# A change to a kernel

A Trainium2 kernel in raw Bass. Each change is traced through the code before it is run; then its result is given, and at the end why.

## The inputs

From the reference program:

~~~python
kernel_name = 'mk_gnn_ffn_d1_gnn_r8_b33e7b'
~~~

The reference program's inputs, by name, type and shape:

~~~text
x: float32 [12500, 256]
src: int32 [200000]
dst: int32 [200000]
L0_gnn_W: float32 [256, 256]
L0_gnn_att_src: float32 [4, 64]
L0_gnn_att_dst: float32 [4, 64]
L0_gnn_bias: float32 [256]
L0_ffn_attention_mask: float32 [8, 1, 1, 512]
L0_ffn_wr: float32 [256, 1]
L0_ffn_br: float32 [1]
L0_ffn_w1: float32 [256, 1024]
L0_ffn_b1: float32 [1024]
L0_ffn_w2: float32 [1024, 256]
L0_ffn_b2: float32 [256]
~~~

## The kernel

This version passes the check below. Parts that the changes do not touch are left out, as marked.

~~~python
from contextlib import ExitStack
import concourse.bass as bass
from concourse import mybir
F32 = mybir.dt.float32
BF16 = mybir.dt.bfloat16
I32 = mybir.dt.int32
I16 = mybir.dt.int16
ALU = mybir.AluOpType
ACT = mybir.ActivationFunctionType
AXX = mybir.AxisListType.X
P = 128
EPS = 1e-5
SLOPE = 0.2
BLOCK = 32
SPREAD = 40.0
EXP_AND_LN = "natural_log_exp_and_others"
def sizes(n, e):
    nw = -(-n // P)
    tiles = -(-e // n) + 1
    ep = -(-(e + P * (tiles + 1)) // (P * BLOCK)) * P * BLOCK
    return nw, tiles, ep
def build(nc, x, edges, dst, W, att_src, att_dst, gbias, wr, br, w1, b1, w2, b2, out, N, E):
    D = W.shape[0]
    H, C = att_src.shape
    F = w1.shape[1]
    NW, TILES, EP = sizes(N, E)
    BATCH = 7
    PAIRS = NW // 2
    K = max(1, int(0.5 * N)) - 1
    ROW = D + H
    DC, FC = D // P, F // P
    NB = NW // BATCH
    DEEP = 4
    VK = 2 * H * 3
    EPP = EP // P
    BPP = EPP // BLOCK
    NBLK = EP // BLOCK
    FLAT = TILES * P
    MASKS = 5
    EDGE = 2
    LOW_BITS = 8
    DIGITS, LOW_DIGITS = (32 - LOW_BITS) // 2, LOW_BITS // 2
    FREED = 6
    COLS = 6
    MAIN = (TILES - 1) * P
    LAST = -(-E * (N - (NW - 1) * P) // (N * P)) + 1
    CONSTS = 3 + DIGITS
    COUNTED = 9
    LOADS = 6
    IN_BANK = 512 // P
    GROUP = 5
    assert BPP % MASKS == 0 and NW % (2 * BATCH) == 0 and (NB - 2) % DEEP == 0 and NB > DEEP and DC == 2 and TILES * VK <= 512
    PIECES = []
    at = 0
# ... lines 55 to 58 left out
    NP = len(PIECES)
    first_in_piece = {a: k for k, (a, _) in enumerate(PIECES)}
    GROUPS = -(-(TILES - 1) // FREED)
    last_in_group = {min((g + 1) * FREED, TILES) - 1 if g < GROUPS - 1 else TILES - 1: g for g in range(GROUPS)}
    with ExitStack() as ctx:
        def sb(name, shape, dt=F32):
            return ctx.enter_context(nc.sbuf_tensor(name, shape, dt))
        def ps(name, shape):
            return ctx.enter_context(nc.psum_tensor(name, shape, F32))
        def sem(name):
            return ctx.enter_context(nc.semaphore(name))
        def sem2(name):
            return [sem(f"{name}{b}") for b in range(2)]
        table = nc.dram_tensor("node_rows", (NW * P, ROW), F32).ap()
        y_dram = nc.dram_tensor("ffn_rows", (NW * P, D), F32).ap()
        dst16_dram = nc.dram_tensor("dst16", (EP,), I16).ap()
        win_dram = nc.dram_tensor("window_table", (NW, COLS), I32).ap()
# ... lines 76 to 82 left out
        w1s = sb("w1s", [P, DC, F])
        w2s = sb("w2s", [P, FC, D])
        b1s = sb("b1s", [P, FC])
        gbs = sb("gbs", [P, D])
        b2_parts = sb("b2_parts", [P, D], BF16)
# ... lines 88 to 112 left out
        xnT = sb("xnT", [P, DC, P])
        hT = sb("hT", [P, FC, P])
        yb = sb("yb", [P, 2, D])
        st6 = sb("st6", [P, 6])
# ... lines 117 to 134 left out
        BD = BATCH * D
        WIDE = ROW + H
# ... lines 137 to 139 left out
        def batch(flat, at, width):
            return flat[:, at:at + BATCH * width].rearrange("p (g c) -> p g c", g=BATCH)
        nb = [batch(rows_flat, b * BD, D) for b in range(2)]
        scratch = 2 * BD
# ... lines 144 to 159 left out
        xmask = oh_flat[:, 2 * NW * H + P:2 * NW * H + (1 + H) * P].rearrange("p (h e) -> p h e", h=H)
        assert kept + 2 * NW * H <= 2 * TILES * P and 2 * NW * H + (1 + H) * P <= EPP
        assert DEEP * BD + 2 * BATCH * WIDE <= NW * D and mask_at + BPP * (NW + 1) // 2 <= 2 * TILES * ROW
        SEARCH = 13 * NW
        dbc_flat = dbc[:, :, :].rearrange("p a e -> p (a e)").bitcast(F32)
# ... lines 165 to 171 left out
        for step, flat, at, tiles in (("sums", rows_flat, 0, (2, 5, 7, 7, 7, 6)), ("sums", oh_flat, SEARCH, (6, 6)), ("sums", dbc_flat, 0, (8,)),
                                      ("sums", parts_flat[:, :].bitcast(F32), 0, (4,)), ("sums", selfr_flat, 0, (2,)), ("rows", steps_flat, 0, (4,)),
                                      ("hidden", w1_flat, 0, (8,)), ("ffn", w2_flat, 0, (8,)), ("ffn", hT_flat, 0, (4,))):
            for count in tiles:
                free_with.append(step)
                yin.append(flat[:, at:at + count * D].rearrange("p (g c) -> p g c", g=count))
                at += count * D
        ROOMS = len(yin)
# ... lines 180 to 214 left out
        after = sb("after", [P, 4])
# ... lines 216 to 228 left out
        def sems(names):
            return [sem(n) for n in names.split()]
        dst_ld, att_ld, b2_ld, w_ld, d16_st, edge_ld, win_st, win_ld = sems(
            "dst_ld att_ld b2_ld w_ld d16_st edge_ld win_st win_ld")
# ... lines 233 to 242 left out
        (oht_ok, loc_ok, oh_ok, lk_ok, dm_ok, zs_ok, zm_ok, zl_ok, diff_ok, ex_ok, exr_ok, agg_ok, selfx_ok,
         self_ok, rden_ok, zn_ok, zb_ok, zmin_ok, zexp_ok, xa_ok, x1_ok, st_ok, mv_ok, ln_ok, rs0_ok, ve_ok, sq_ok,
         half_ok, rstd_ok, xn_ok, base_ok, wcol_ok, wt_ok, tr_ok, xnT_ok, h_ok, hT_ok, y_ok, yb_ok) = sems(
            "oht_ok loc_ok oh_ok lk_ok dm_ok zs_ok zm_ok zl_ok diff_ok ex_ok exr_ok agg_ok selfx_ok "
            "self_ok rden_ok zn_ok zb_ok zmin_ok zexp_ok xa_ok x1_ok st_ok mv_ok ln_ok rs0_ok ve_ok sq_ok "
            "half_ok rstd_ok xn_ok base_ok wcol_ok wt_ok tr_ok xnT_ok h_ok hT_ok y_ok yb_ok")
        (x_ends, x_dbc, x_row, x_oht, x_step, x_oh, x_lk, x_dm, x_diff, x_ex, x_sc,
         x_go, x_done) = sems(
# ... lines 251 to 256 left out
        def bc(v, n):
            return v.rearrange("(a n) -> a n", a=1).broadcast_to([P, n])
        def nodes(t, first, count):
            return t[bass.ds(first * P, count * P), :].rearrange("(g p) c -> p g c", p=P)
        def two_by_two(eng, turns, body, last_peeled=False, first_peeled=1):
            for i in range(first_peeled):
                for b in range(2):
                    body(2 * i + b, i, b)
            with eng.Fori(first_peeled, turns - last_peeled) as i:
                for b in range(2):
                    body(2 * i + b, i, b)
            if last_peeled:
                for b in range(2):
                    body(2 * (turns - 1) + b, turns - 1, b)
# ... lines 271 to 281 left out
        def known(n, least):
            return not isinstance(n, int) or n >= least
        def tiles_of(w):
            return LAST if isinstance(w, int) and w == NW - 1 else TILES
        def wait_apart(eng, *waits):
            waits = [(semaphore, value if isinstance(value, int) else eng.to_reg(value)) for semaphore, value in waits]
            eng.wait_ge(pool_const, CONSTS)
            for semaphore, value in waits:
                eng.wait_ge(semaphore, value)
        def entry(eng, w, k, most):
            return eng.value_load(win[0:1, bass.ds(COLS * w + k, 1)], min_val=0, max_val=most)
        def for_extra(eng, w, body):
            n = entry(eng, w, 1, EP // P)
            with eng.If(n > 0):
                before = entry(eng, w, 2, NW * EP // P)
                with eng.Fori(0, n) as j:
                    body(j, before + j)
        def in_edges(at):
            return nc.s_assert_within(at, 0, EP - P, skip_runtime_bounds_check_because="a window's tiles begin before its last edge")
        def if_exact(eng, body):
            flag = eng.value_load(exact[0:1, 0:1], min_val=0, max_val=1)
            with eng.If(flag > 0):
                with eng.Fori(0, NW) as w:
                    n = entry(eng, w, 3, EP // P)
                    before = entry(eng, w, 4, NW * EP // P)
                    with eng.If(n > 0):
                        with eng.Fori(0, n) as j:
                            body(w, j, before + j)
        block = ctx.enter_context(nc.Block())
        @block.sync
        def _(sp):
            def load_x(g, q):
                sp.dma_start(xb[q], nodes(x, g * BATCH, BATCH)).then_inc(x_ld[q], 16)
# ... lines 315 to 320 left out
            def store_rows(g, b, at=0, count=BATCH):
                wait_apart(sp, (xpc_ok, BATCH * g + at + count))
                sp.dma_start(nodes(table, g * BATCH + at, count), po[b][:, at:at + count, 0:ROW]).then_inc(tab_st[b], 16)
            def batch_io(g, t, b, r, q):
                if not isinstance(g, int) or g + DEEP < NB:
                    wait_apart(sp, (norm_ok, BATCH * (g + 1)))
                    load_x(g + DEEP, q)
                if known(g, 1):
                    store_rows(g - 1, 1 - b)
                if isinstance(g, int) and g == 1:
                    sp.wait_ge(d16_ok, 1)
                    sp.dma_start(dst16_dram.rearrange("(p e) -> p e", p=P), dst16).then_inc(d16_st, 16)
            def first_edge(w):
                return 0 if isinstance(w, int) and w == 0 else entry(sp, w, 0, EP - FLAT)
            def load_ends(w, i, b, first):
                if known(w, 2):
                    wait_apart(sp, (gath[b], 16 * (TILES - 1) * i), (gath_last[b], 16 * i), (loc_ok, w - 1))
                before = tiles_of(w) - 1
                sp.dma_start(ends[:, b, 0:before, :], edges[bass.ds(first, before * P), :].rearrange("(p t) v -> p t v", t=before)).then_inc(ld_ends[b], 16)
                with nc.allow_non_contiguous_dma("an edge to a partition"):
                    sp.dma_start(ends[:, b, before:before + 1, :], edges[bass.ds(first + before * P, P), :].rearrange("(p t) v -> p t v", t=1)).then_inc(ld_ends[b], 16)
            def load_targets(w, b, first):
                if known(w, 2):
                    wait_apart(sp, (lk_ok, w - 1))
                flat = tiles_of(w) * P
                sp.dma_start(dbc[:, b, 0:flat], dst16_dram[bass.ds(first, flat)].rearrange("(a e) -> a e", a=1).broadcast_to([P, flat])).then_inc(ld_dbc[b], 16)
# ... lines 347 to 360 left out
            def exact_loads(w, j, k):
                first = in_edges(entry(sp, w, 0, EP - FLAT) + j * P)
                wait_apart(sp, (m_done, k + 1))
                with nc.allow_non_contiguous_dma("an edge to a partition"):
                    sp.dma_start(xends[:, :], edges[bass.ds(first, P), :]).then_inc(m_ends, 16)
            if_exact(sp, exact_loads)
            def window(w, i, b):
                if not isinstance(w, int) or w + 1 < NW:
                    first = first_edge(w + 1)
                    load_targets(w + 1, 1 - b, first)
# ... lines 371 to 377 left out
                    extra_loads(w - 1)
            def extra_loads(w):
                if isinstance(w, int) and w == 0:
                    sp.wait_ge(parts_ok, 1)
                def load(j, k):
                    after = entry(sp, w, 0, EP - FLAT) + tiles_of(w) * P
                    at = in_edges(after + j * P)
                    wait_apart(sp, (x_done, k + 1))
                    with nc.allow_non_contiguous_dma("an edge to a partition"):
                        sp.dma_start(xends[:, :], edges[bass.ds(at, P), :]).then_inc(x_ends, 16)
                    sp.dma_start(xdbc[:, :], dst16_dram[bass.ds(at, P)].rearrange("(a e) -> a e", a=1).broadcast_to([P, P])).then_inc(x_dbc, 16)
                for_extra(sp, w, load)
            two_by_two(sp, PAIRS, window, last_peeled=True)
            extra_loads(NW - 1)
            def load_y(c):
                first, count, r = chunks[c]
                sp.dma_start(yin[r][:, 0:count, :], nodes(y_dram, first, count)).then_inc(y_ld[r], 16)
            def load_free(step):
                for r in range(ROOMS):
                    if free_with[r] == step:
                        load_y(r)
            sp.wait_ge(agg_ok, NW)
            sp.wait_ge(y_st[0], 16 * (PAIRS - 2))
            sp.wait_ge(y_st[1], 16 * (PAIRS - 2))
            load_free("sums")
            sp.wait_ge(wt_ok, NW)
            sp.wait_ge(base_ok, NW)
            sp.wait_ge(tr_ok, NW)
            load_free("rows")
            sp.wait_ge(h_ok, FC * NW)
            load_free("hidden")
            sp.wait_ge(y_ok, NW)
            load_free("ffn")
            sp.wait_ge(y_st[0], 16 * (PAIRS - 1))
            sp.wait_ge(y_st[1], 16 * (PAIRS - 1))
            for c, (first, count, _) in enumerate(chunks + [(NW - 2, 2, None)]):
                sp.wait_ge(out_ok, c + 1)
                sp.dma_start(nodes(out, first, count), base[:, first:first + count, :]).then_inc(out_st, 16)
                if c + ROOMS < len(chunks):
                    load_y(c + ROOMS)
            sp.wait_ge(out_st, 16 * (len(chunks) + 1))
        @block.gpsimd
        def _(pool):
            nc.gpsimd.memset(ones[:, :], 1.0).then_inc(pool_const, 1)
            nc.gpsimd.memset(minus_half[:, :], -0.5).then_inc(pool_const, 1)
            nc.gpsimd.memset(dst_all[:, EPP:EPP + 1], NW * P).then_inc(pool_const, 1)
            for place in range(DIGITS):
                nc.gpsimd.memset(powers[:, place:place + 1], float(4 ** place)).then_inc(pool_const, 1)
            steps = [0]
            def then(ins):
                steps[0] += 1
                ins.then_inc(bias_step, 1)
                pool.wait_ge(bias_step, steps[0])
            def bias_parts(bias, parted, ready):
                rest = bias
                for k in range(3):
                    then(nc.gpsimd.tensor_copy(bias_b[:, k, :], rest))
                    if k < 2:
                        then(nc.gpsimd.tensor_tensor(bias_f[1], rest, bias_b[:, k, :], ALU.subtract))
                        rest = bias_f[1]
                for k in range(3):
                    then(nc.gpsimd.tensor_scalar(bias_b[:, k, :], bias_b[:, k, :], ident[:, k:k + 1], None, ALU.mult))
                then(nc.gpsimd.tensor_tensor(parted, bias_b[:, 0, :], bias_b[:, 1, :], ALU.add))
                nc.gpsimd.tensor_tensor(parted, parted, bias_b[:, 2, :], ALU.add).then_inc(ready, 1)
            def edge_order():
                pool.wait_ge(dst_ld, 32)
                by_block = dst_all[:, 0:EPP].rearrange("p (n e) -> p n e", e=BLOCK)
                nc.gpsimd.tensor_copy(block_first, by_block[:, :, 0]).then_inc(falls_ok, 1)
                nc.gpsimd.tensor_tensor(falls, dst_all[:, 0:EPP], dst_all[:, 1:EPP + 1], ALU.subtract).then_inc(falls_ok, 1)
            def rstd_batch(g, t, b, r, q):
                if isinstance(g, int) and g == NB - 1:
                    pool.wait_ge(block_ok, 1)
                    for k in range(2):
                        pool.indirect_dma_start(out=edge_dst[0:NW, k, :], out_offset=None, in_=dst.rearrange("(n e) -> n e", e=BLOCK),
                                                in_offset=bass.IndirectOffsetOnAxis(ap=edge_block[0:NW, k:k + 1], axis=0)).then_inc(edge_ld, 16)
                wait_apart(pool, (aggr_ok, g + 1), *([(norm_ok, BATCH * (g - 1))] if known(g, 2) else []))
                nc.gpsimd.tensor_scalar(rs_b[:, b, :], mv_b[:, b, :, 1], EPS, None, ALU.add).then_inc(vareps_b, 1)
                wait_apart(pool, (vareps_b, g + 1))
                nc.gpsimd.tensor_tensor(rs_b[:, b, :], rs_b[:, b, :], minus_half[:, :], ALU.pow).then_inc(rstd_b, 1)
                if isinstance(g, int) and g == 1:
                    edge_order()
            batches(pool, rstd_batch, last_peeled=True)
# ... lines 460 to 465 left out
            def gather_row(k, arrived, started):
                with pool.If(k > 0):
                    pool.inc_swdge_sem([arrived], [16], mode="sub").then_inc(started, 1)
                with pool.If(k < 1):
                    pool.sem_inc(started, 1)
                pool.indirect_dma_start(out=xrow[:, :], out_offset=None, in_=table,
                                        in_offset=bass.IndirectOffsetOnAxis(ap=xends[:, 0:1], axis=0)).then_inc(arrived, 16)
            def exact_gather(w, j, k):
                wait_apart(pool, (m_ends, 16 * k + 16))
                gather_row(k, m_row, m_go)
            def window(w, i, b):
                if not known(w, 2):
                    pool.wait_ge(ld_ends[b], 32 * (i + 1))
                def gather(t, arrived):
                    pool.indirect_dma_start(out=rows[:, b, t, :], out_offset=None, in_=table,
                                            in_offset=bass.IndirectOffsetOnAxis(ap=ends[:, b, t, 0:1], axis=0)).then_inc(arrived, 16)
                last = tiles_of(w) - 1
                for t in range(last):
                    if known(w, 2) and t % FREED == 0:
                        wait_apart(pool, *([(ld_ends[b], 32 * (i + 1))] if t == 0 else []), (freed[t // FREED], w - 1))
                    gather(t, gath[b])
                if known(w, 2):
# ... lines 488 to 490 left out
                    with pool.If(some < 1):
                        pool.inc_swdge_sem([gath_last[b]], [16])
                else:
                    gather(last, gath_last[b])
                if isinstance(w, int) and w == 0:
                    pool.wait_ge(win_ld, 16)
                    pool.wait_ge(exact_ok, 1)
                    if_exact(pool, exact_gather)
                def extra_gather(j, k):
                    wait_apart(pool, (x_ends, 16 * k + 16))
                    gather_row(k, x_row, x_go)
                for_extra(pool, w, extra_gather)
            two_by_two(pool, PAIRS, window, last_peeled=True)
        @block.scalar
        def _(act):
# ... lines 506 to 515 left out
            act.dma_start(w2s[:, :, :], w2.rearrange("(c p) n -> p c n", p=P)).then_inc(w_ld, 16)
            with nc.allow_non_contiguous_dma("a bias by column of the hidden layer"):
                act.dma_start(b1s[:, :], b1.rearrange("(c p) -> p c", p=P)).then_inc(w_ld, 16)
            act.dma_start(wrs[:, :], bc(wr.rearrange("d o -> (d o)"), D)).then_inc(w_ld, 16)
            act.dma_start(brs[:, :], bc(br, 1)).then_inc(w_ld, 16)
            def row_copy(n, g, t, b, turn):
                act.wait_ge(xp_ok, n + 1)
                if t == 0 and known(g, 2):
                    act.wait_ge(tab_st[b], 16 * turn)
                    act.wait_ge(asd_ok, g - 1)
                nc.scalar.copy(po[b][:, t, :], ag_ps[(b + t) % 2][:, 0:WIDE]).then_inc(xpc_ok, 1)
            def batch_copies(g, turn, b, r, q):
                if isinstance(g, int) and g == 1:
                    act.wait_ge(dst_ld, 32)
                    nc.scalar.copy(dst16, dst_all[:, 0:EPP]).then_inc(d16_ok, 1)
                for t in range(BATCH):
                    n = BATCH * g + t
                    act.wait_ge(trb_ok, n + 1)
                    if known(n, 2):
                        act.wait_ge(xp_ok, n - 1)
                    nc.scalar.copy(xnT2[:, (b + t) % 2], tr2[(b + t) % 2]).then_inc(trc_ok, 1)
                    if t >= 1:
                        row_copy(n - 1, g, t - 1, b, turn)
                    elif known(g, 1):
                        row_copy(n - 1, g - 1, BATCH - 1, 1 - b, turn)
            batches(act, batch_copies)
            row_copy(NW - 1, NB - 1, BATCH - 1, 1, NB // 2 - 1)
            act.wait_ge(sdiff_ok, 1)
            nc.scalar.activation(exself[:, :, :], exself[:, :, :], ACT.Exp).then_inc(exself_ok, 1)
            act.wait_ge(win_ld, 16)
            act.wait_ge(w_ld, 16 * LOADS)
            def turn(w):
                act.wait_ge(tr_ok, w + 1)
                if known(w, 1):
                    act.wait_ge(h_ok, FC * w)
                nc.scalar.copy(xnT[:, :, :], tr2[0]).then_inc(xnT_ok, 1)
            def gelu(w):
                if known(w, 1):
                    act.wait_ge(y_ok, w)
                for m in range(FC):
                    if m % IN_BANK == 0:
                        act.wait_ge(h_ok, FC * w + m + IN_BANK)
                    nc.scalar.activation(hT[:, m, :], h_ps[:, m * P:(m + 1) * P], ACT.Gelu_apprx_tanh, bias=b1s[:, m:m + 1]).then_inc(hT_ok, 1)
                nc.scalar.preload_act_table_set(EXP_AND_LN)
            def store(w, i, b):
                act.wait_ge(y_ok, w + 1)
                if known(w, 2):
                    act.wait_ge(y_st[b], 16 * i)
                nc.scalar.copy(yb[:, b, :], y_ps[:, 0:D]).then_inc(yb_ok, 1)
                if isinstance(w, int) and w >= NW - 2:
                    return
                act.wait_ge(yb_ok, w + 1)
                act.dma_start(y_dram[bass.ds(w * P, P), :], yb[:, b, :]).then_inc(y_st[b], 16)
            def exponentials(w, b):
                act.wait_ge(diff_ok, w + 1)
                nc.scalar.activation(ex_ps[:, 0:tiles_of(w), :], diff[:, 0:tiles_of(w), :], ACT.Exp).then_inc(ex_ok, 1)
                nc.scalar.activation(rows[:, b, 0:tiles_of(w), D:ROW], diff[:, 0:tiles_of(w), :], ACT.Exp).then_inc(exr_ok, 1)
            def window(w, i, b):
                last = isinstance(w, int) and w == NW - 1
                def extra_exp(j, k):
                    act.wait_ge(x_diff, k + 1)
                    nc.scalar.activation(xrow[:, D:ROW], xdiff[:, :], ACT.Exp).then_inc(x_ex, 1)
                for_extra(act, w, extra_exp)
                if known(w, 1):
                    after_sum(w - 1, 1 - b)
                if last:
                    after_sum(w, b)
                    store(w - 3, i - 2 + b, 1 - b)
                    turn(w - 1)
                    gelu(w - 2)
                    store(w - 2, i - 1, b)
                    return
                if not isinstance(w, int) or w < NW - 2:
                    exponentials(w + 1, 1 - b)
                if known(w, 1):
                    turn(w - 1)
                if known(w, 3):
                    store(w - 3, i - 2 + b, 1 - b)
                if known(w, 2):
                    gelu(w - 2)
                if isinstance(w, int) and w == NW - 2:
                    exponentials(w + 1, 1 - b)
            def after_sum(w, b):
                act.wait_ge(zmin_ok, w + 1)
                nc.scalar.activation(zexp[:, :], zmin[:, :], ACT.Exp).then_inc(zexp_ok, 1)
                act.wait_ge(ve_ok, w + 1)
                nc.scalar.activation(lnv[:, b:b + 1], vareps[:, b:b + 1], ACT.Ln).then_inc(ln_ok, 1)
                act.wait_ge(ln_ok, w + 1)
                nc.scalar.activation(rs0[:, b:b + 1], lnv[:, b:b + 1], ACT.Exp, scale=-0.5).then_inc(rs0_ok, 1)
            nc.scalar.preload_act_table_set(EXP_AND_LN)
            exponentials(0, 0)
            two_by_two(act, PAIRS, window, last_peeled=True, first_peeled=3)
            turn(NW - 1)
            gelu(NW - 2)
            store(NW - 2, PAIRS - 1, 0)
            gelu(NW - 1)
            store(NW - 1, PAIRS - 1, 1)
        @block.tensor
        def _(pe):
            pe.sem_inc(x_done, 1)
            pe.sem_inc(m_done, 1)
            pe.wait_ge(const_ok, 1)
            nc.tensor.matmul(y_ps[:, 0:1], iota_d[0:1, :], ones[0:1, 0:1], start=True, stop=True).then_inc(col_ok, 1)
            pe.wait_ge(const_ok, COUNTED)
            pe.wait_ge(ones_bf_ok, 1)
            def project(n, parity):
                if isinstance(n, int) and n == 0:
                    pe.wait_ge(wext_ok, 1)
                pe.wait_ge(trc_ok, n + 1)
                if known(n, 2):
                    pe.wait_ge(xpc_ok, n - 1)
                for c in range(DC):
                    last = nc.tensor.matmul(ag_ps[parity % 2][:, 0:WIDE], xnT2[:, parity % 2, c, :], wext[:, c, :],
                                            start=(c == 0), stop=(c == DC - 1))
                last.then_inc(xp_ok, 1)
            def batch_products(g, turn, b, r, q):
                for t in range(BATCH):
                    n = BATCH * g + t
                    if isinstance(g, int) and n == BATCH * (NB - DEEP + 1) + BATCH // 2:
                        pe.wait_ge(earlier_ok, MASKS)
                        for m in range(0, BPP, GROUP):
                            nc.tensor.matmul(y_ps[:, 0:GROUP * (NW + 1)], ones_bf[:, :], earlier[:, m:m + GROUP, :].rearrange("p n w -> p (n w)"),
                                             start=(m == 0), stop=(m + GROUP == BPP)).then_inc(blocks_ok, 1)
                        pe.wait_ge(earlier_ok, MASKS + 1)
                        nc.tensor.matmul(lk_ps[:, 0:1], ones[:, :], broken[:, :], start=True, stop=True).then_inc(blocks_ok, 1)
                    pe.wait_ge(norm_ok, n + 1)
                    if isinstance(g, int) and n == BATCH * NB - EDGE - 1:
                        pe.wait_ge(count_ok, 1)
                        nc.tensor.matmul(lk_ps[0:NW, 2:4], below[0:NW, 0:NW], count_f[0:NW, :], start=True, stop=True).then_inc(before_ok, 1)
# ... lines 645 to 659 left out
            def exact_turn(w, j, k):
                pe.wait_ge(m_mask, k + 1)
                for h in range(H):
                    last = nc.tensor.transpose(xl_ps[:, h * P:(h + 1) * P], xmask[:, h, :], ident[:, :])
                last.then_inc(m_tr, 1)
# ... lines 665 to 668 left out
            def node_parts(w):
                return parts[:, bass.ds(w, 1), :, :].rearrange("p w v k -> p (w v k)")
            def look_up(w, b):
                pe.wait_ge(oht_ok, w + 1)
                if known(w, 1):
                    pe.wait_ge(dm_ok, w)
                before = tiles_of(w) - 1
                by_tile = oht[:, b, 0:before * P].rearrange("p (e t) -> p t e", t=before)
                for t in range(before + 1):
                    last = nc.tensor.matmul(lk_ps[:, VK * t:VK * (t + 1)], by_tile[:, t, :] if t < before else oht[:, b, before * P:(before + 1) * P], node_parts(w), start=True, stop=True)
                last.then_inc(lk_ok, 1)
            def turn(w):
                pe.wait_ge(xn_ok, w + 1)
                if known(w, 1):
                    pe.wait_ge(xnT_ok, w)
                for c in range(DC):
                    last = nc.tensor.transpose(tr2[0][:, c, :], xn[:, c * P:(c + 1) * P], ident[:, :])
                last.then_inc(tr_ok, 1)
            def hidden(w, ms=range(FC)):
                if 0 in ms:
                    pe.wait_ge(xnT_ok, w + 1)
                    if known(w, 1):
                        pe.wait_ge(hT_ok, FC * w)
                for m in ms:
                    for c in range(DC):
                        last = nc.tensor.matmul(h_ps[:, m * P:(m + 1) * P], w1s[:, c, m * P:(m + 1) * P], xnT[:, c, :],
                                                start=(c == 0), stop=(c == DC - 1))
                    last.then_inc(h_ok, 1)
            def ffn_out(w, ms=range(FC)):
                if 0 in ms and known(w, 1):
                    pe.wait_ge(yb_ok, w)
                if not isinstance(w, int):
                    pe.wait_ge(hT_ok, FC * w + FC)
                for m in ms:
                    if isinstance(w, int):
                        pe.wait_ge(hT_ok, FC * w + m + 1)
                    nc.tensor.matmul(y_ps[:, 0:D], hT[:, m, :], w2s[:, m, :], start=(m == 0), stop=False)
                if FC - 1 in ms:
                    nc.tensor.matmul(y_ps[:, 0:D], ones_bf[:, :], b2_parts[:, :], start=False, stop=True).then_inc(y_ok, 1)
            def window(w, i, b):
                if known(w, 2):
                    turn(w - 2)
                if not isinstance(w, int) or w + 1 < NW:
                    look_up(w + 1, 1 - b)
                else:
                    ffn_out(w - 3)
                pe.wait_ge(oh_ok, w + 1)
                if known(w, 2):
                    pe.wait_ge(zn_ok, w - 1)
                pe.wait_ge(exr_ok, w + 1)
                for t in range(tiles_of(w)):
                    if t in first_in_piece:
                        pe.wait_ge(scaled[first_in_piece[t]], w + 1)
                    product = nc.tensor.matmul(ag_ps[b][:, 0:ROW], oh[:, b, t, :], rows[:, b, t, :], start=(t == 0), stop=False)
                    if t in last_in_group:
                        product.then_inc(freed[last_in_group[t]], 1)
                def extra_products(j, k):
                    pe.wait_ge(x_oht, k + 1)
                    nc.tensor.matmul(xl_ps[:, 0:VK], xoht[:, :], node_parts(w), start=True, stop=True).then_inc(x_lk, 1)
                    pe.wait_ge(x_sc, k + 1)
                    nc.tensor.matmul(ag_ps[b][:, 0:ROW], xoh[:, :], xrow[:, :], start=False, stop=False).then_inc(x_done, 1)
                for_extra(pe, w, extra_products)
                pe.wait_ge(self_ok, w + 1)
                nc.tensor.matmul(ag_ps[b][:, 0:ROW], ident[:, :], selfr[:, b, :], start=False, stop=True).then_inc(agg_ok, 1)
                if known(w, 3) and not (isinstance(w, int) and w == NW - 1):
                    ffn_out(w - 3)
                if known(w, 2):
                    hidden(w - 2)
                if isinstance(w, int) and w == NW - 1:
                    turn(w - 1)
            look_up(0, 0)
            two_by_two(pe, PAIRS, window, last_peeled=True, first_peeled=2)
            turn(NW - 1)
            between = {}
            for r, part, w in ((1, hidden, NW - 2), (4, ffn_out, NW - 2), (6, hidden, NW - 1), (8, ffn_out, NW - 1)):
                between[r], between[r + 1] = (part, w, 0), (part, w, 1)
            between[0] = (ffn_out, NW - 3, 1)
            ffn_out(NW - 3, range(FC // 2))
            def total(r):
                pe.wait_ge(cnt_ok, r + 1)
                nc.tensor.matmul(lk_ps[:, 0:3], ones[:, :], cnt[:, :], start=True, stop=True).then_inc(tot_ok, 1)
            for r in range(DIGITS + 1):
                total(r)
                if r in between:
                    part, w, k = between[r]
                    part(w, range(k * FC // 2, (k + 1) * FC // 2))
            pe.wait_ge(level_ok, 1)
            undecided = pe.value_load(level[0:1, 0:1], min_val=0, max_val=1)
            with pe.If(undecided > 0):
                for r in range(DIGITS + 1, DIGITS + 1 + LOW_DIGITS + 1):
                    total(r)
                pe.wait_ge(tie_ok, 1)
                nc.tensor.matmul(lk_ps[:, 0:NW], below[:, :], tie, start=True, stop=True)
                nc.tensor.matmul(xl_ps[:, 0:NW], ones[:, :], tie, start=True, stop=True).then_inc(rank_ok, 1)
        @block.vector
        def _(dve):
            taken = [0]
            def then(ins):
                taken[0] += 1
                ins.then_inc(pre, 1)
                dve.wait_ge(pre, taken[0])
            def constants():
                dve.wait_ge(pool_const, CONSTS)
                nc.vector.tensor_tensor_scan(iota_d[:, :], ones[:, :], ones[:, :], -1.0, ALU.mult, ALU.add).then_inc(const_ok, 1)
                dve.wait_ge(const_ok, 1)
                nc.vector.tensor_scalar(base_id[:, :], iota_d[:, 0:NW + 1], float(P), None, ALU.mult).then_inc(const_ok, 1)
                dve.wait_ge(col_ok, 1)
                nc.vector.tensor_copy(node_id[:, 0:1], y_ps[:, 0:1]).then_inc(const_ok, 1)
                dve.wait_ge(const_ok, 3)
                nc.vector.tensor_scalar(ident[:, :], iota_d[:, :], node_id[:, 0:1], None, ALU.is_equal).then_inc(const_ok, 1)
                nc.vector.tensor_scalar(below[:, :], iota_d[:, :], node_id[:, 0:1], None, ALU.is_gt).then_inc(const_ok, 1)
                nc.vector.tensor_scalar(node_id[:, 1:NW], base_id[:, 1:NW], node_id[:, 0:1], None, ALU.add).then_inc(const_ok, 1)
                nc.vector.tensor_scalar(wv[0:NW, 0, 0:1], node_id[0:NW, 0:1], float(P), None, ALU.mult).then_inc(const_ok, 1)
                nc.vector.tensor_scalar(wv[0:NW, 0, 1:2], node_id[0:NW, 0:1], float(P), float(P), ALU.mult, ALU.add).then_inc(const_ok, 1)
                nc.vector.tensor_scalar(fewer[:, :], node_id[:, 0:1], float(NW - 1), float((TILES - LAST) * P), ALU.is_ge, ALU.mult).then_inc(const_ok, 1)
                dve.wait_ge(const_ok, COUNTED)
            def attention_columns():
                dve.wait_ge(att_ld, 16 * 3)
                for n in range(2 * DC):
                    last = nc.vector.tensor_tensor(wext_mul[n][:, :], wext[:, n % DC, 0:D], att_b[n // DC], ALU.mult)
                last.then_inc(wext_mul_ok, 1)
                dve.wait_ge(wext_mul_ok, 1)
                for n in range(2 * DC):
                    k = ROW - H + n // DC * H
                    last = nc.vector.tensor_reduce(wext[:, n % DC, k:k + H], wext_mul[n][:, :].rearrange("p (h c) -> p h c", h=H), AXX, ALU.add)
                last.then_inc(wext_ok, 1)
            def norm(g, b, q):
                dve.wait_ge(rstd_b, g + 1)
                if known(g, 2):
                    dve.wait_ge(trb_ok, BATCH * (g - 1))
                for t in range(BATCH):
                    nc.vector.tensor_scalar(nb[b][:, t, :], xb[q][:, t, :], mv_b[:, b, t, 0:1], rs_b[:, b, t:t + 1], ALU.subtract, ALU.mult).then_inc(norm_ok, 1)
            def keep_asd(g, b):
                dve.wait_ge(xpc_ok, BATCH * (g + 1))
                nc.vector.tensor_copy(asd[:, bass.ds(g * BATCH, BATCH), :], po[b][:, :, D:WIDE]).then_inc(asd_ok, 1)
            def batch_stats(g, turn, b, r, q):
                wait_apart(dve, (x_ld[q], 16 * (r + 1)), *([(aggr_ok, g)] if known(g, 1) else []))
                for t in range(BATCH):
                    last = nc.vector.bn_stats(st_b[:, t, :], xb[q][:, t, :])
# ... lines 808 to 811 left out
                last.then_inc(aggr_ok, 1)
                if isinstance(g, int) and g == 0:
                    attention_columns()
                    norm(0, 0, 0)
                if known(g, 2):
                    norm(g - 1, 1 - b, (q - 1) % DEEP)
                    keep_asd(g - 2, b)
                if isinstance(g, int):
                    for m in {NB - DEEP: [0, 1, 2], NB - DEEP + 1: [3, 4]}.get(g, []):
                        mask(m)
# ... lines 822 to 827 left out
            def mask(m):
                if m == 0:
                    dve.wait_ge(falls_ok, 2)
                n = BPP // MASKS
                nc.vector.tensor_tensor(earlier[:, m * n:(m + 1) * n, :], block_first[:, m * n:(m + 1) * n].unsqueeze(2).broadcast_to([P, n, NW + 1]),
                                        base_id[:, :].unsqueeze(1).broadcast_to([P, n, NW + 1]), ALU.is_lt).then_inc(earlier_ok, 1)
            def window_blocks():
                dve.wait_ge(blocks_ok, BPP // GROUP)
                then(nc.vector.tensor_reduce(counted[:, :], y_ps[:, 0:GROUP * (NW + 1)].rearrange("p (n w) -> p w n", n=GROUP), AXX, ALU.add))
                for k in range(2):
                    then(nc.vector.tensor_tensor_reduce(own_block[0:NW, :], counted[0:NW, k:k + NW], ident[0:NW, 0:NW], 1.0, 0.0, ALU.mult, ALU.add, wv[0:NW, 1, k:k + 1]))
                then(nc.vector.tensor_scalar(wv[0:NW, 1, :], wv[0:NW, 1, :], -1.0, 0.0, ALU.add, ALU.max))
                nc.vector.tensor_copy(edge_block[0:NW, :], wv[0:NW, 1, :]).then_inc(block_ok, 1)
# ... lines 841 to 909 left out
            def flat(a):
                return a.rearrange("p w h -> p (w h)")
            then(nc.vector.tensor_tensor(sz[:, :, :], asd[:, :, 0:H], dm[:, :, 0:H], ALU.add))
            then(nc.vector.tensor_tensor(sm[:, :, :], dm[:, :, H:2 * H], dm[:, :, 0:H], ALU.add))
# ... lines 914 to 927 left out
            def one_hots_turned(w, i, b):
                n = tiles_of(w)
                flat = n * P
                dve.wait_ge(ld_dbc[b], 16 * (i + 1))
                nc.vector.tensor_scalar(oht[:, b, 0:flat], dbc[:, b, 0:flat], node_id[:, bass.ds(w, 1)], None, ALU.is_equal).then_inc(oht_ok, 1)
                dve.wait_ge(ld_ends[b], 32 * (i + 1))
                if known(w, 1):
                    dve.wait_ge(oh_ok, w)
                nc.vector.tensor_scalar(dloc[:, 0:n], ends[:, b, 0:n, 1], base_id[:, bass.ds(w, 1)], None, ALU.subtract).then_inc(loc_ok, 1)
            def one_hots(w, b):
                dve.wait_ge(loc_ok, w + 1)
                n = tiles_of(w)
                nc.vector.tensor_tensor(oh[:, b, 0:n, :], iota_ps.unsqueeze(1).broadcast_to([P, n, P]),
                                        dloc[:, 0:n].unsqueeze(2).broadcast_to([P, n, P]), ALU.is_equal).then_inc(oh_ok, 1)
            def edge_sums(w):
                dve.wait_ge(lk_ok, w + 1)
                n = tiles_of(w)
                nc.vector.tensor_reduce(edge_dm[:, 0:n, :].rearrange("p t h -> p (t h)"), lk_ps[:, 0:n * VK].rearrange("p (v k) -> p v k", k=3), AXX, ALU.add).then_inc(dm_ok, 1)
            def exponents(w, i, b):
                n = tiles_of(w)
                def flat(a):
                    return a[:, 0:n, :].rearrange("p t h -> p (t h)")
                dve.wait_ge(dm_ok, w + 1)
                dve.wait_ge(gath[b], 16 * ((TILES - 1) * i + n - 1))
                dve.wait_ge(gath_last[b], 16 * (i + 1))
                nc.vector.tensor_tensor(zz[:, 0:n, :], rows[:, b, 0:n, D:ROW], edge_dm[:, 0:n, 0:H], ALU.add).then_inc(zs_ok, 1)
                dve.wait_ge(zs_ok, w + 1)
                nc.vector.scalar_tensor_tensor(out=flat(zl), in0=flat(zz), scalar=SLOPE, in1=flat(zz), op0=ALU.mult, op1=ALU.max).then_inc(zl_ok, 1)
                dve.wait_ge(zl_ok, w + 1)
                nc.vector.tensor_tensor(zc[:, 0:n, :], zl[:, 0:n, :], edge_dm[:, 0:n, H:2 * H], ALU.min).then_inc(zm_ok, 1)
                dve.wait_ge(zm_ok, w + 1)
                if known(w, 1):
                    dve.wait_ge(exr_ok, w)
                nc.vector.tensor_tensor(diff[:, 0:n, :], zc[:, 0:n, :], edge_dm[:, 0:n, H:2 * H], ALU.subtract).then_inc(diff_ok, 1)
            def weigh(w, i, b):
                dve.wait_ge(ex_ok, w + 1)
                for k, (a, most) in enumerate(PIECES):
                    m = min(most, tiles_of(w) - a)
                    if m <= 0:
                        break
                    v = rows[:, b, a:a + m, 0:D].rearrange("p t (h c) -> p t h c", h=H)
                    e = ex_ps[:, a:a + m, :].unsqueeze(3).broadcast_to([P, m, H, C])
                    nc.vector.tensor_tensor(v, v, e, ALU.mult).then_inc(scaled[k], 1)
            def weigh_self(w, i, b):
                dve.wait_ge(ld_self[b], 16 * (i + 1))
                e = exself[:, bass.ds(w, 1), :].rearrange("p w h -> p (w h)")
                v = selfr[:, b, 0:D].rearrange("p (h c) -> p h c", h=H)
                nc.vector.tensor_tensor(v, v, e.unsqueeze(2).broadcast_to([P, H, C]), ALU.mult).then_inc(selfx_ok, 1)
                nc.vector.tensor_copy(selfr[:, b, D:ROW], e).then_inc(self_ok, 1)
# ... lines 977 to 999 left out
            def residual(w, i, b):
                dve.wait_ge(agg_ok, w + 1)
                nc.vector.reciprocal(rden[:, :], ag_ps[b][:, D:ROW]).then_inc(rden_ok, 1)
                dve.wait_ge(rden_ok, w + 1)
                nc.vector.tensor_tensor(zag[:, :].rearrange("p (h c) -> p h c", h=H), ag_ps[b][:, 0:D].rearrange("p (h c) -> p h c", h=H),
                                        rden[:, :].unsqueeze(2).broadcast_to([P, H, C]), ALU.mult).then_inc(zn_ok, 1)
                dve.wait_ge(zn_ok, w + 1)
                nc.vector.tensor_tensor(zag[:, :], zag[:, :], gbs[:, :], ALU.add).then_inc(zb_ok, 1)
                dve.wait_ge(zb_ok, w + 1)
                nc.vector.tensor_scalar(zmin[:, :], zag[:, :], 0.0, None, ALU.min).then_inc(zmin_ok, 1)
                dve.wait_ge(ld_x, 16 * (i + 1))
                x1 = base[:, bass.ds(w, 1), :].rearrange("p w c -> p (w c)")
                nc.vector.scalar_tensor_tensor(out=zag[:, :], in0=zag[:, :], scalar=0.0, in1=x1, op0=ALU.max, op1=ALU.add).then_inc(xa_ok, 1)
                dve.wait_ge(xa_ok, w + 1)
                dve.wait_ge(zexp_ok, w + 1)
                nc.vector.scalar_tensor_tensor(out=x1, in0=zexp[:, :], scalar=-1.0, in1=zag[:, :], op0=ALU.add, op1=ALU.add).then_inc(x1_ok, 1)
                wait_apart(dve, (x1_ok, w + 1))
                nc.vector.bn_stats(st6[:, :], x1).then_inc(st_ok, 1)
                wait_apart(dve, (st_ok, w + 1))
                nc.vector.bn_aggr(mv[:, b, :], st6[:, :]).then_inc(mv_ok, 1)
                dve.wait_ge(mv_ok, w + 1)
                nc.vector.tensor_scalar(vareps[:, b:b + 1], mv[:, b, 1:2], EPS, None, ALU.add).then_inc(ve_ok, 1)
            def route(w, b):
                dve.wait_ge(rs0_ok, w + 1)
                nc.vector.scalar_tensor_tensor(out=sq[:, :], in0=rs0[:, b:b + 1], scalar=rs0[:, b:b + 1], in1=vareps[:, b:b + 1], op0=ALU.mult, op1=ALU.mult).then_inc(sq_ok, 1)
                dve.wait_ge(sq_ok, w + 1)
                nc.vector.tensor_scalar(half[:, :], sq[:, :], -0.5, 1.5, ALU.mult, ALU.add).then_inc(half_ok, 1)
                dve.wait_ge(half_ok, w + 1)
                nc.vector.tensor_tensor(rstd[:, :], rs0[:, b:b + 1], half[:, :], ALU.mult).then_inc(rstd_ok, 1)
                dve.wait_ge(rstd_ok, w + 1)
                if known(w, 1):
                    dve.wait_ge(tr_ok, w)
                x1 = base[:, bass.ds(w, 1), :].rearrange("p w c -> p (w c)")
                nc.vector.tensor_scalar(xn[:, :], x1, mv[:, b, 0:1], rstd[:, 0:1], ALU.subtract, ALU.mult).then_inc(xn_ok, 1)
                dve.wait_ge(xn_ok, w + 1)
                nc.vector.tensor_tensor(x1, x1, xn[:, :], ALU.add).then_inc(base_ok, 1)
                nc.vector.tensor_tensor_reduce(junk[:, :], xn[:, :], wrs[:, :], 1.0, 0.0, ALU.mult, ALU.add, wcol[:, b:b + 1]).then_inc(wcol_ok, 1)
                dve.wait_ge(wcol_ok, w + 1)
                nc.vector.tensor_copy(wt[:, bass.ds(w, 1)], wcol[:, b:b + 1]).then_inc(wt_ok, 1)
            def window(w, i, b):
                more = not isinstance(w, int) or w + 1 < NW
                if not isinstance(w, int) or w < NW - 1:
                    edge_sums(w)
                if more:
                    one_hots_turned(w + 1, i + b, 1 - b)
                if not isinstance(w, int) or w < NW - 1:
                    exponents(w, i, b)
                weigh(w, i, b)
                weigh_self(w, i, b)
                for_extra(dve, w, lambda j, k: extra_tile(w, k))
                if known(w, 1):
                    residual(w - 1, i - 1 + b, 1 - b)
                if more:
                    one_hots(w + 1, 1 - b)
                if isinstance(w, int) and w == NW - 2:
                    edge_sums(NW - 1)
                    exponents(NW - 1, PAIRS - 1, 1)
                if not more:
                    residual(w, i, b)
                if known(w, 1):
                    route(w - 1, 1 - b)
            then(nc.vector.tensor_copy(iota_ps, iota_d[:, :]))
            one_hots_turned(0, 0, 0)
            one_hots(0, 0)
            two_by_two(dve, PAIRS, window, last_peeled=True)
            then(nc.vector.tensor_scalar(valid, node_id[:, :], float(N), None, ALU.is_lt))
            then(nc.vector.memset(kth[:, :], float(K)))
            then(nc.vector.memset(cnt[:, :], 0.0))
            route(NW - 1, 1)
            dve.wait_ge(wt_ok, NW)
            dve.wait_ge(base_ok, NW)
            then(nc.vector.tensor_scalar(wt[:, :], wt[:, :], brs[:, 0:1], None, ALU.add))
            bits = wt[:, :].bitcast(I32)
            then(nc.vector.tensor_scalar(sgn, bits, 31, None, ALU.arith_shift_right))
            then(nc.vector.tensor_scalar(sgn, sgn, -2 ** 31, None, ALU.bitwise_or))
            then(nc.vector.tensor_tensor(key, bits, sgn, ALU.bitwise_xor))
            then(nc.vector.tensor_scalar(sgn, key, LOW_BITS, 2 ** (32 - LOW_BITS) - 1, ALU.logical_shift_right, ALU.bitwise_and))
            then(nc.vector.tensor_copy(khi, sgn))
            then(nc.vector.scalar_tensor_tensor(out=khi, in0=khi, scalar=1.0, in1=valid, op0=ALU.add, op1=ALU.mult))
            then(nc.vector.tensor_scalar(khi, khi, -1.0, None, ALU.add))
            rounds = [0]
            def totals():
                rounds[0] += 1
                dve.wait_ge(tot_ok, rounds[0])
            def search(keys, digits):
                then(nc.vector.tensor_scalar(thr[:, :], iota_d[:, 0:4], float(4 ** (digits - 1)), None, ALU.mult))
                for place in range(digits - 1, -1, -1):
                    for j in range(3):
                        last = nc.vector.tensor_scalar(marks[j], keys, thr[:, j + 1:j + 2], 0.0, ALU.is_ge, ALU.add, accum_out=cnt[:, j:j + 1])
                    last.then_inc(cnt_ok, 1)
                    then(nc.vector.tensor_scalar(after[:, :], iota_d[:, 0:4], 4.0 ** (place - 1) if place else 0.0, thr[:, 0:1], ALU.mult, ALU.add))
                    totals()
                    then(nc.vector.tensor_scalar(got[:, :], lk_ps[:, 0:3], kth[:, 0:1], 0.0, ALU.is_ge, ALU.add, accum_out=nge[:, :]))
                    then(nc.vector.scalar_tensor_tensor(out=thr[:, :], in0=powers[:, place:place + 1].broadcast_to([P, 4]), scalar=nge[:, 0:1], in1=after[:, :], op0=ALU.mult, op1=ALU.add))
                then(nc.vector.tensor_copy(cur[:, :], thr[:, 0:1]))
            def take_above(keys):
                nc.vector.tensor_scalar(above, keys, cur[:, 0:1], 0.0, ALU.is_gt, ALU.add, accum_out=cnt[:, 0:1])
                nc.vector.tensor_scalar(tie, keys, cur[:, 0:1], 0.0, ALU.is_ge, ALU.add, accum_out=cnt[:, 1:2]).then_inc(cnt_ok, 1)
                totals()
# ... lines 1099 to 1125 left out
            for c, (first, count, r) in enumerate(chunks + [(NW - 2, 2, None)]):
                if r is None:
                    dve.wait_ge(yb_ok, NW)
                else:
                    dve.wait_ge(y_ld[r], 16 * (c // ROOMS + 1))
                held = yb if r is None else yin[r]
                for t in range(count):
                    w = first + t
                    last = nc.vector.scalar_tensor_tensor(out=base[:, w, :], in0=held[:, t, :], scalar=coef[:, w:w + 1], in1=base[:, w, :], op0=ALU.mult, op1=ALU.add)
                last.then_inc(out_ok, 1)
def kernel(**inputs):
# ... lines 1137 to 1147 left out
    ins = {k: nc.dram_tensor(f"in_{k}", a.shape, my.dt.from_np(a.dtype), kind="ExternalInput").ap() for k, a in arrays.items()}
    out = nc.dram_tensor("out", arrays["x"].shape, F32, kind="ExternalOutput").ap()
# ... lines 1150 to 1152 left out
    r = run(nc, [{f"in_{k}": a for k, a in arrays.items()}], core_ids=[0])
    return r.results[0]["out"][:n]
~~~

## The check

Each version is built for the chip and then run in the instruction-level simulator with its race detector on. The run must end, and the outputs must be finite and agree with the reference within bounds. A version can fail by a data race, a semaphore race, a deadlock, NaN or inf, wrong values, a read of memory that it has not written, or a refusal by the build. The simulator fills memory that was never written with NaN and refuses most reads of bytes that still belong to an earlier tile.

## Change 1, to the kernel above

~~~diff
--- before.py
+++ after.py
@@ -404,15 +404,17 @@
             sp.wait_ge(base_ok, NW)
             sp.wait_ge(tr_ok, NW)
             load_free("rows")
-            sp.wait_ge(h_ok, FC * NW)
-            load_free("hidden")
-            sp.wait_ge(y_ok, NW)
-            load_free("ffn")
             sp.wait_ge(y_st[0], 16 * (PAIRS - 1))
             sp.wait_ge(y_st[1], 16 * (PAIRS - 1))
             for c, (first, count, _) in enumerate(chunks + [(NW - 2, 2, None)]):
                 sp.wait_ge(out_ok, c + 1)
                 sp.dma_start(nodes(out, first, count), base[:, first:first + count, :]).then_inc(out_st, 16)
+                if c == 1:
+                    sp.wait_ge(h_ok, FC * NW)
+                    load_free("hidden")
+                if c == 3:
+                    sp.wait_ge(y_ok, NW)
+                    load_free("ffn")
                 if c + ROOMS < len(chunks):
                     load_y(c + ROOMS)
             sp.wait_ge(out_st, 16 * (len(chunks) + 1))
@@ -556,7 +558,8 @@
                     if m % IN_BANK == 0:
                         act.wait_ge(h_ok, FC * w + m + IN_BANK)
                     nc.scalar.activation(hT[:, m, :], h_ps[:, m * P:(m + 1) * P], ACT.Gelu_apprx_tanh, bias=b1s[:, m:m + 1]).then_inc(hT_ok, 1)
-                nc.scalar.preload_act_table_set(EXP_AND_LN)
+                if not isinstance(w, int) or w < NW - 4:
+                    nc.scalar.preload_act_table_set(EXP_AND_LN)
             def store(w, i, b):
                 act.wait_ge(y_ok, w + 1)
                 if known(w, 2):
@@ -580,21 +583,27 @@
                     after_sum(w - 1, 1 - b)
                 if last:
                     after_sum(w, b)
+                    store(w - 4, i - 2, b - 1)
+                    gelu(w - 3)
                     store(w - 3, i - 2 + b, 1 - b)
                     turn(w - 1)
                     gelu(w - 2)
                     store(w - 2, i - 1, b)
+                    gelu(w - 1)
+                    turn(w)
+                    store(w - 1, i, 1 - b)
+                    gelu(w)
+                    store(w, i, b)
                     return
-                if not isinstance(w, int) or w < NW - 2:
-                    exponentials(w + 1, 1 - b)
+                exponentials(w + 1, 1 - b)
                 if known(w, 1):
                     turn(w - 1)
+                if isinstance(w, int) and w == NW - 2:
+                    return
                 if known(w, 3):
                     store(w - 3, i - 2 + b, 1 - b)
                 if known(w, 2):
                     gelu(w - 2)
-                if isinstance(w, int) and w == NW - 2:
-                    exponentials(w + 1, 1 - b)
             def after_sum(w, b):
                 act.wait_ge(zmin_ok, w + 1)
                 nc.scalar.activation(zexp[:, :], zmin[:, :], ACT.Exp).then_inc(zexp_ok, 1)
@@ -605,11 +614,6 @@
             nc.scalar.preload_act_table_set(EXP_AND_LN)
             exponentials(0, 0)
             two_by_two(act, PAIRS, window, last_peeled=True, first_peeled=3)
-            turn(NW - 1)
-            gelu(NW - 2)
-            store(NW - 2, PAIRS - 1, 0)
-            gelu(NW - 1)
-            store(NW - 1, PAIRS - 1, 1)
         @block.tensor
         def _(pe):
             pe.sem_inc(x_done, 1)
@@ -710,8 +714,6 @@
                     turn(w - 2)
                 if not isinstance(w, int) or w + 1 < NW:
                     look_up(w + 1, 1 - b)
-                else:
-                    ffn_out(w - 3)
                 pe.wait_ge(oh_ok, w + 1)
                 if known(w, 2):
                     pe.wait_ge(zn_ok, w - 1)
@@ -730,20 +732,19 @@
                 for_extra(pe, w, extra_products)
                 pe.wait_ge(self_ok, w + 1)
                 nc.tensor.matmul(ag_ps[b][:, 0:ROW], ident[:, :], selfr[:, b, :], start=False, stop=True).then_inc(agg_ok, 1)
-                if known(w, 3) and not (isinstance(w, int) and w == NW - 1):
+                if isinstance(w, int) and w == NW - 1:
+                    ffn_out(w - 4)
+                    turn(w - 1)
+                    return
+                if known(w, 3) and not (isinstance(w, int) and w == NW - 2):
                     ffn_out(w - 3)
                 if known(w, 2):
                     hidden(w - 2)
-                if isinstance(w, int) and w == NW - 1:
-                    turn(w - 1)
             look_up(0, 0)
             two_by_two(pe, PAIRS, window, last_peeled=True, first_peeled=2)
-            turn(NW - 1)
             between = {}
-            for r, part, w in ((1, hidden, NW - 2), (4, ffn_out, NW - 2), (6, hidden, NW - 1), (8, ffn_out, NW - 1)):
+            for r, part, w in ((0, ffn_out, NW - 4), (2, hidden, NW - 3), (5, ffn_out, NW - 3), (7, hidden, NW - 2), (10, ffn_out, NW - 2)):
                 between[r], between[r + 1] = (part, w, 0), (part, w, 1)
-            between[0] = (ffn_out, NW - 3, 1)
-            ffn_out(NW - 3, range(FC // 2))
             def total(r):
                 pe.wait_ge(cnt_ok, r + 1)
                 nc.tensor.matmul(lk_ps[:, 0:3], ones[:, :], cnt[:, :], start=True, stop=True).then_inc(tot_ok, 1)
@@ -752,6 +753,10 @@
                 if r in between:
                     part, w, k = between[r]
                     part(w, range(k * FC // 2, (k + 1) * FC // 2))
+                if r == 9:
+                    turn(NW - 1)
+            hidden(NW - 1)
+            ffn_out(NW - 1)
             pe.wait_ge(level_ok, 1)
             undecided = pe.value_load(level[0:1, 0:1], min_val=0, max_val=1)
             with pe.If(undecided > 0):
@@ -1051,13 +1056,13 @@
                     residual(w - 1, i - 1 + b, 1 - b)
                 if more:
                     one_hots(w + 1, 1 - b)
-                if isinstance(w, int) and w == NW - 2:
-                    edge_sums(NW - 1)
-                    exponents(NW - 1, PAIRS - 1, 1)
                 if not more:
                     residual(w, i, b)
                 if known(w, 1):
                     route(w - 1, 1 - b)
+                if isinstance(w, int) and w == NW - 2:
+                    edge_sums(NW - 1)
+                    exponents(NW - 1, PAIRS - 1, 1)
             then(nc.vector.tensor_copy(iota_ps, iota_d[:, :]))
             one_hots_turned(0, 0, 0)
             one_hots(0, 0)
~~~

### Trace

1. The hunks in order.
 - SP tail: the waits on `h_ok` and `y_ok`, with `load_free("hidden")` and `load_free("ffn")`, move into the output loop at `c == 1` and `c == 3`.
 - `gelu`: the table preload is skipped for an integer `w` of at least NW-4.
 - ScalarE `window`: the last window gains `store(w - 4, i - 2, b - 1)`, `gelu(w - 3)` and the closing turn/gelu/store calls. Window NW-2 returns after `turn(w - 1)`. The calls after the loop go. Touched: `yb`, `y_st`, `yb_ok`, `xnT`, `hT`, `y_ps`.
 - PE `window`: `ffn_out(w - 3)` is dropped at NW-2, and `ffn_out(w - 4)` and `turn(w - 1)` are placed at NW-1. The `between` table changes, `turn(NW - 1)` moves to after round 9, and `hidden(NW-1)` and `ffn_out(NW-1)` follow the loop.
 - DVE `window`: `edge_sums(NW-1)` and `exponents(NW-1)` move behind `route`.

2. SP loads. Does a moved load starve the output loop? The room list gives 11 "sums" rooms, then 1 "rows", then 1 "hidden" at index 12 and 2 "ffn" at 13 and 14. DVE takes chunks in order with `dve.wait_ge(y_ld[r], ...)`. Chunks 0 and 1 lie in "sums" rooms, so `out_ok` can reach 2 before the hidden load is needed. The same holds for `c == 3` and rooms 13 and 14. The loads still follow `sp.wait_ge(h_ok, FC * NW)` and `sp.wait_ge(y_ok, NW)`, so the weight and hT reads are over. The chunk list itself is in left-out lines, and no fault shows here.

3. Preload. Does an Exp follow a skipped preload? With `last_peeled=True` only NW-2 and NW-1 arrive as integers at the end, so `gelu(NW-5)`, called from window NW-3 inside the Fori, still preloads. `gelu(NW-4)` first runs in the last window, after `after_sum(w, b)`. The later ScalarE work printed is copies and Gelu. Closed.

4. PE coverage. `DIGITS` is (32-8)//2 = 12, so r runs 0 to 12. Window NW-2 runs `turn(NW-4)`, `look_up(NW-1)`, its sums and `hidden(NW-4)`. Window NW-1 runs `turn(NW-3)`, its sums, `ffn_out(NW-5)` and `turn(NW-2)`. Rounds 0 and 1 hold ffn_out(NW-4); 2 and 3 hidden(NW-3); 5 and 6 ffn_out(NW-3); 7 and 8 hidden(NW-2); 9 `turn(NW-1)`; 10 and 11 ffn_out(NW-2). Then come hidden(NW-1) and ffn_out(NW-1). Every window has each part once, in increasing order, so `h_ok`, `y_ok` and `tr_ok` still count as the waits assume.

5. DVE order. Window NW-2 now runs residual(NW-3), one_hots(NW-1), route(NW-3), then exponents(NW-1). `route(NW-3)` needs `rs0_ok` from `after_sum(NW-3)`, which ScalarE runs before `exponentials(NW-1, 1)`. It also waits `tr_ok` >= NW-3, met by PE's turn(NW-4) at the start of window NW-2. ScalarE's `turn(NW-3)` needs PE's turn(NW-3), first in PE's window NW-1, and that needs `xn_ok` from route(NW-3). No cycle there.

6. ScalarE's last window. w = NW-1 = 2*(PAIRS-1)+1, so i = PAIRS-1 and b = 1. The order is store(NW-5), gelu(NW-4), store(NW-4), turn(NW-2), gelu(NW-3), store(NW-3), gelu(NW-2), turn(NW-1), store(NW-2), gelu(NW-1), store(NW-1). ffn_out(NW-4) waits `yb_ok` >= NW-4, given by store(NW-5); gelu(NW-4) waits `y_ok` >= NW-4, given by ffn_out(NW-5). The sequence interlocks, subject to the slot arguments.

7. Are the slot arguments right?
 - store(NW-4, PAIRS-2, 0): NW-4 = 2*(PAIRS-2), correct.
 - store(NW-3, PAIRS-2, 1): NW-3 = 2*(PAIRS-2)+1, correct.
 - store(NW-2, PAIRS-1, 0) and store(NW-1, PAIRS-1, 1): correct.
 - `store(w - 4, i - 2, b - 1)`: NW-5 = 2*(PAIRS-3)+1 is odd, so its slot is 1, but `b - 1` is 0. This call uses `yb[:, 0, :]` and `y_st[0]`.

8. What holds slot 0 at that moment? The preceding store is store(NW-6, PAIRS-3, 0), called by window NW-3 (`i - 2 + b` with i = PAIRS-2, b = 1). It copied into `yb[:, 0, :]` and issued `act.dma_start(y_dram[...], yb[:, b, :]).then_inc(y_st[b], 16)`. It is the even store numbered PAIRS-2, so its completion takes `y_st[0]` to 16*(PAIRS-2).
 The new call waits `act.wait_ge(y_st[b], 16 * i)` with b = 0, i = PAIRS-3: only 16*(PAIRS-3). That value was already required before store(NW-6) wrote the slot, so it says nothing of that DMA.

9. Does something else order the DMA's read of slot 0 before `nc.scalar.copy(yb[:, b, :], y_ps[:, 0:D])`? `act.wait_ge(y_ok, w + 1)` follows PE work, and `yb_ok` counts copies, not DMAs. SP's `sp.wait_ge(y_st[0], 16 * (PAIRS - 2))` leads only to loads, which lead to nothing ScalarE waits on before this point. The Trainium skill's DMA page makes the full semaphore increment the sign that a transfer is done; issuing it earlier from the same engine is not. The DMA's read of `yb[:, 0, :]` and the copy's write to it are therefore unordered: a data race on SBUF.

10. What follows if execution continues? The DMA of NW-5 also counts on `y_st[0]`, possibly beside that of NW-6, so the wait of store(NW-4) for 16*(PAIRS-2) can be met by mixed increments. `y_st[1]` has only windows 1, 3, ..., NW-7, which is PAIRS-3 stores. store(NW-3, PAIRS-2, 1) waits `y_st[1]` >= 16*(PAIRS-2), and the missing 16 went to `y_st[0]`. ScalarE would stop there for ever. SP's wait for 16*(PAIRS-1) on `y_st[1]` could not be met either.

11. Weighing. The hang in step 10 is certain on every schedule if the run gets that far. The unordered write in step 9 lies earlier, at the first new store of the last window, and is present whatever the DMA timing, so a detector that works by ordering reports it before ScalarE reaches the stuck wait. The forecast is a data race on `yb[:, 0, :]`, with deadlock as the next candidate should the detector let the old DMA pass as long finished.

Verdict before the run: it fails with a data race (chance of passing: 3 in 100).

### Result

The version failed with a data race.

~~~text
RaceCondition: Single-core race (core 0)
WRITE(yb) without proper synchronization with prior op READ(yb) that updates y_st0 to 752, but this WRITE only waited on y_st0 >= 736. The prior op is SDMA packets on HWDGE queue of Activation (qActDynamicHW) engines 0,1,2,3,4,5,6,7,8,9,10,11,12,13,14,15 (#101 on engine 0).
Prior Instruction I-2813 : ACT DMACopy out=[dt.float32@ffn_rows_set:R[Activation_tmp_2811][[256, 128], [1, 256]], R64[Activation_bcreg1_lo:Activation_bcreg1_hi]] in=[dt.float32@yb_set:[[512, 128], [1, 256]], R64[Activation_bcreg1_lo:Activation_bcreg1_hi]] queue=qActDynamicHW mode=Copy oob_is_err=True cce_op=AluOpType.bypass single_packet=False ant_dge_precooked=True  update:S[y_st0]+=16
Current Instruction I-2928 : ACT TensorCopy wait:S[y_st0]>=736 out=[dt.float32@yb_set:[[512, 128], [1, 256]]] in=[dt.float32@y_ps_set:[[512, 128], [1, 256]]]  update:S[yb_ok]++1
~~~

## Trying a fix

Steps 7 to 9 of the trace found this fault. `store(w - 4, i - 2, b - 1)` takes slot 0 for an odd window: with PAIRS = 49, I-2928 waits `y_st0` >= 736 (16*46), while I-2813 lifts it to 752 (16*47). Slot `b` supplies the missing order.

~~~diff
--- before.py
+++ after.py
@@ -584,5 +584,5 @@
                 if last:
                     after_sum(w, b)
-                    store(w - 4, i - 2, b - 1)
+                    store(w - 4, i - 2, b)
                     gelu(w - 3)
                     store(w - 3, i - 2 + b, 1 - b)
~~~

Window NW-5 now uses slot 1 and waits `y_st[1]` >= 16*(PAIRS-3), which its last store, NW-7, supplies. Its own DMA brings 16*(PAIRS-2), as `store(w - 3, i - 2 + b, 1 - b)` and SP require, so the hang of step 10 goes too. The other new slots and counts agree. The remaining risk is `turn(NW - 1)`, now after round 9, should left-out lines let search storage share bytes with `xn`; a pass is likely. Chance of passing: 91 in 100.

The patched version passed the check.

The pass confirms the slot as the fault and that no second one stops this run; the patched version was not run on a chip. The patch cures: it gives up no overlap and no part of the change. The forecast quotes the wrong call: in the last window `store(w - 3, i - 2 + b, 1 - b)` is window NW-4 on slot 0; `store(w - 2, i - 1, b)` needs the 16*(PAIRS-2). Its worry about `xn` was a guess at left-out lines.

## Why change 1 failed

The rule comes from the message, and the Trainium skill's DMA page agrees: only the full increment shows that a DMA has finished; issue order on ScalarE does not. Before the change, window NW-2 stored window NW-5 through `store(w - 3, i - 2 + b, 1 - b)`, whose turn and slot agree.

A chip would be harmed: the overwrite is possible, and `store(w - 2, i - 1, b)` would hang by the code's arithmetic (not run).

The trace in hindsight. The trace's forecast was right, and steps 7 to 9 decided it.

Step 2 rested partly on the left-out chunk list, and said so. The pass of the patched version, which changes only the slot, settles for the simulator the doubts of steps 2 to 6 about the moved loads, the preload and the reordering. The hang of step 10 holds by count but was not run, since the race stopped the run first.

To carry over. When a software pipeline's tail is unrolled by hand with explicit turn and slot arguments, recompute each call's window, slot parity and semaphore target, and check that the target counts every earlier DMA out of that slot.
